# A change to a kernel

A Trainium2 kernel in raw Bass. Each change is traced through the code before it is run; then its result is given, and at the end why.

## The inputs

From the reference program:

~~~python
kernel_name = 'mk_vit_tower_d2_tok_img512_r4_921aa7'
~~~

The reference program's inputs, by name, type and shape:

~~~text
x: float32 [64, 3, 224, 224]
L0_tok_W: float32 [128, 2352]
L0_tok_b: float32 [128]
L0_tok_class_token: float32 [1, 128]
L0_tok_pos_embed: float32 [65, 128]
L0_attn_W_in: float32 [256, 128]
L0_attn_b_in: float32 [256]
L0_attn_W_out: float32 [128, 128]
L0_attn_b_out: float32 [128]
L0_attn_A: float32 [128]
L0_attn_B: float32 [128]
L0_attn_gamma: float32 [128]
L0_attn_beta: float32 [128]
L0_ffn_router_w: float32 [8, 128]
L0_ffn_router_b: float32 [8]
L0_ffn_fc1_w: float32 [8, 512, 128]
L0_ffn_fc1_b: float32 [8, 512]
L0_ffn_fc2_w: float32 [8, 128, 256]
L0_ffn_fc2_b: float32 [8, 128]
L1_attn_W_Q: float32 [128, 128]
L1_attn_b_Q: float32 [128]
L1_attn_W_K: float32 [128, 128]
L1_attn_b_K: float32 [128]
L1_attn_W_V: float32 [128, 128]
L1_attn_b_V: float32 [128]
L1_attn_W_O: float32 [128, 128]
L1_attn_b_O: float32 [128]
L1_ffn_ln1_g: float32 [128]
L1_ffn_ln1_b: float32 [128]
L1_ffn_Wq: float32 [128, 128]
L1_ffn_bq: float32 [128]
L1_ffn_Wk: float32 [128, 128]
L1_ffn_bk: float32 [128]
L1_ffn_Wv: float32 [128, 128]
L1_ffn_bv: float32 [128]
L1_ffn_Wo: float32 [128, 128]
L1_ffn_bo: float32 [128]
L1_ffn_gate_W: float32 [128, 8]
L1_ffn_gate_b: float32 [8]
L1_ffn_W1: float32 [8, 128, 512]
L1_ffn_b1: float32 [8, 512]
L1_ffn_W2: float32 [8, 512, 128]
L1_ffn_b2: float32 [8, 128]
~~~

## The kernel

This version passes the check below. Parts that the changes do not touch are left out, as marked.

~~~python
from contextlib import ExitStack
import concourse.bass as bass
from concourse import mybir
F32 = mybir.dt.float32
I32 = mybir.dt.int32
BF16 = mybir.dt.bfloat16
ALU = mybir.AluOpType
ACT = mybir.ActivationFunctionType
AX = mybir.AxisListType
D = 128
B = 64
S = 65
NP = S - 1
GI = 8
G = B // GI
GT = GI * S
TP = 104
T = GT // TP
NT = G * T
# ... lines 20 to 24 left out
E = 8
TOP = (2, 1)
ET = 128
NE = tuple(-(-((k * B * S + E * (ET - 1)) // ET) // 8) * 8 for k in TOP)
# ... lines 29 to 31 left out
HALF = GI // 2 * S
CAP = B * S + ET
CHOOSE = (12, 6)
SETTLE = 5
EPS = 1e-5
# ... lines 37 to 51 left out
def build_program(nc, d):
    ctx = ExitStack()
    with ctx:
# ... lines 55 to 58 left out
        ps = ctx.enter_context(nc.psum_tensor("ps", [128, 8, 512], F32))
# ... lines 60 to 77 left out
        slot = sb("slot", [TP, 2, NT], I32)
# ... lines 79 to 82 left out
        chose = sb("chose", [TP, 2, NT, E])
        place = sb("place", [TP, 2, NT])
        largest_is, ranked_id, without, pos = (sb(n, [TP, T, E]) for n in ("largest_is", "ranked_id", "without", "pos"))
        lowest = sb("lowest", [TP, T])
        chosen = sb("chosen", [TP, T + 1, E])
        picked = sb("picked", [TP, 2, T, E])
        next_row = sb("next_row", [TP, E])
# ... lines 90 to 110 left out
        keysM, at = carve(at, D, (2, GI, H, S))
        qT, at = carve(at, D, (2, GT))
        vals, at = carve(at, S, (2, GI, H, HA))
# ... lines 114 to 145 left out
        tokT = sb("tokT", [D, GI, S])
# ... lines 147 to 154 left out
        state = sb("state", [D, GI, S])
# ... lines 156 to 167 left out
        def tok_psum(bank, n=T):
            return ps[0:TP, bank:bank + 2, :].rearrange("p a n -> p (a n)")[:, 0:n * D]\
                .rearrange("p (t d) -> p t d", d=D)
        def tok_tile(bank, t):
            return ps[0:TP, bank + t // 4, t % 4 * D:(t % 4 + 1) * D]
        def feat_tile(bank, t):
            k = t // 3
            return ps[:, bank + k, (t - 3 * k) * TP:(t - 3 * k + 1) * TP]
# ... lines 176 to 211 left out
        def stand(eng, sem_, value):
            eng.wait_ge(sem_, value)
            eng.sem_inc(s_stood, 1)
# ... lines 215 to 219 left out
        def norm_means(dve, q, count):
            stats, mv = q["tiles"][0:2]
            stand(dve, q["stats_ready"], count)
# ... lines 223 to 228 left out
        def norm_spread(pool, q, count, eps=None):
            _, mv, spread, rstd = q["tiles"]
            stand(pool, q["mean_ready"], count)
            if eps is None:
                ins = pool.tensor_scalar(spread[:, :], mv[:, :, 1], EPS, None, ALU.add)
            else:
                ins = pool.tensor_tensor(spread[:, :], mv[:, :, 1], eps[:, :], ALU.add)
            ins.then_inc(q["spread_ready"], 1)
            pool.wait_ge(q["spread_ready"], count)
            pool.tensor_tensor(rstd[:, :], spread[:, :], halves[:, :], ALU.pow).then_inc(q["rstd_ready"], 1)
        def norm_apply(dve, q, dst, src, count, r=None):
# ... lines 240 to 244 left out
            for t in range(T):
                last = dve.tensor_scalar(dst[:, t, :], src[:, t, :], mv[:, t, 0:1], rstd[:, t:t + 1],
                                         ALU.subtract, ALU.mult)
            return last
        rs = [{n: sem(f"route{k}_{n}") for n in ("step", "chose", "ranked", "settled")} for k in range(2)]
        s_gap = sem("logit_gaps_ready")
        s_exp = sem("exponentials_ready")
        s_tiles = sem("expert_tiles_ready")
        def steps(eng, emit, first, inner, last):
            for i in range(first[0], first[1]):
                emit(i, i % 2)
            a = first[1]
            with eng.Fori(0, inner // 2) as k:
                for j in range(2):
                    emit(2 * k + (a + j), (a + j) % 2)
            for i in range(a + inner, last):
# ... lines 261 to 267 stand in the diff
                if g >= 2:
                    sp.wait_ge(p1["patch_mm"], g - 1)
                for k, (a, b) in enumerate(PARTS):
                    sp.dma_start(xs[:, par, a:b, :], d["xa"][g, :, a:b, :]).then_inc(x_in[par][k], 16)
                sp.dma_start(xs[0:KR, par, KF, :], d["xr"][g]).then_inc(x_in[par][2], 16)
            emit(0)
            emit(1)
            with sp.Fori(0, 3) as k:
                for par in range(2):
                    g = 2 * k + (2 + par)
                    sp.wait_ge(p1["patch_mm"], g - 1)
# ... lines 279 to 283 left out
        def out_tiles(a, b):
            bank, first = (7, 0) if a < 4 else (6, 4)
            return ps[0:TP, bank, (a - first) * D:(b - first) * D].rearrange("p (t d) -> p t d", d=D)
        def p1_tensor(pe):
# ... lines 288 to 301 left out
            def project(g):
                pe.wait_ge(q["normT_ready"], g + 1)
                pe.wait_ge(q["h_saved"], g + 1)
                for m, bank in ((M_Z, 2), (M_G, 4)):
                    for k, (o, n) in enumerate(SPLIT):
                        last = pe.matmul(ps[:, bank + k, 0:n], mats[:, m, :], xT[:, o:o + n], start=True, stop=True)
                last.then_inc(q["zg_mm"], 1)
            def project_out(g):
                pe.wait_ge(q["state_ready"], GI * g + GI)
# ... lines 311 to 316 left out
            def turn_router(g):
# ... lines 318 to 320 left out
                after(pe, rs[0]["settled"], SETTLE * (g - 1) + 2 if not isinstance(g, int) or g else 0)
# ... lines 322 to 332 left out
            def emit(i, par):
                use = i // 2 + 1 if isinstance(i, int) else None
                full = has(i, 0, G)
                def chunks(a, b):
                    for c in range(a, b):
                        rows_n = 128 if c < KF else KR
                        last = pe.matmul(ps[:, par, :], wp[0:rows_n, c, :], xs[0:rows_n, par, c, :],
                                         start=(c == 0), stop=(c == KF))
                    return last
                def loaded(k):
                    per = 32 if k == 2 else 16
                    if use is not None:
                        pe.wait_ge(x_in[par][k], per * use)
                    else:
                        pe.wait_ge(x_in[par][k], (i - par) * (per // 2) + per)
# ... lines 348 to 359 stand in the diff
                    chunks(5, 6)
                    loaded(1)
                    chunks(6, 10)
                if has(i, 1, G + 1):
                    turn_norm(i - 1)
                if full:
                    chunks(10, 12)
                    loaded(2)
                if has(i, 1, G + 1):
                    project(i - 1)
                if full:
                    chunks(12, 19).then_inc(q["patch_mm"], 1)
# ... lines 372 to 374 left out
                if has(i, 1, G + 1):
                    project_out(i - 1)
                if has(i, 3, G + 3):
                    pe.wait_ge(q["gate_ready"], up_to(i))
                    rank(pe, 0, i - 3, 5)
            steps(pe, emit, P1_FIRST, P1_INNER, P1_LAST)
        def p1_scalar(act):
            q = p1
            def emit(i, par):
                if has(i, 1, G + 1):
                    g = i - 1
                    act.wait_ge(q["tok_turned"], g + 1)
                    act.activation(h_tok[:, bass.ts(g, T), :], tok_psum(2), ACT.Copy).then_inc(q["h_saved"], 1)
                if has(i, 3, G + 3):
# ... lines 389 to 394 left out
                    last = act.activation(xf_all[:, bass.ts(g, T), :], xf[:, :, :], ACT.Copy)
                    last.then_inc(q["xfT_kept"], 1)
                if has(i, 1, G + 1):
# ... lines 398 to 409 left out
            steps(act, emit, P1_FIRST, P1_INNER, P1_LAST)
        def shrink(dve, g):
            q = p1
            n = SHRINK * g
            def then(ins, k):
                ins.then_inc(q["shrink_step"], 1)
                dve.wait_ge(q["shrink_step"], n + k)
            then(dve.tensor_reduce(largest[:, :], y[:, :, :], AX.X, ALU.max, apply_absolute_value=True), 1)
            then(dve.tensor_scalar(largest[:, :], largest[:, :], 1.0, None, ALU.max), 2)
            then(dve.reciprocal(shrunk[:, :], largest[:, :]), 3)
            dve.tensor_tensor(y[:, :, :], y[:, :, :], shrunk[:, :].unsqueeze(2).broadcast_to([TP, T, D]), ALU.mult)
            dve.tensor_scalar(limit[:, :], shrunk[:, :], 2.0 ** 64, 1e12, ALU.mult, ALU.min)
            then(dve.scalar_tensor_tensor(out=eps_shrunk[:, :], in0=shrunk[:, :], scalar=EPS, in1=shrunk[:, :],
                                          op0=ALU.mult, op1=ALU.mult), 4)
            dve.tensor_tensor(limit2[:, :], limit[:, :], limit[:, :], ALU.mult)
            then(dve.tensor_scalar(eps_shrunk2[:, :], eps_shrunk[:, :], 1e-30, None, ALU.max), 5)
        def judge(dve, g):
            q = p1
            mv, rstd = norm_tiles[1][1], norm_tiles[1][3]
            n = SHRINK * g
            dve.wait_ge(n_out["rstd_ready"], 2 * g + 1)
            dve.scalar_tensor_tensor(out=in_range[:, :], in0=mv[:, :, 1], scalar=float(D), in1=limit2[:, :],
                                     op0=ALU.mult, op1=ALU.is_lt).then_inc(q["shrink_step"], 1)
# ... lines 433 to 439 stand in the diff
                dve.wait_ge(q["patch_mm"], g + 1)
                after(dve, q["tok_turned"], g)
                dve.scalar_tensor_tensor(out=tokT[:, :, 1:S],
                                         in0=ps[:, par, :].rearrange("p (a s) -> p a s", s=NP),
                                         scalar=cols[:, C_TOKB:C_TOKB + 1],
                                         in1=posT[:, 1:S].unsqueeze(1).broadcast_to([D, GI, NP]),
                                         op0=ALU.add, op1=ALU.mult).then_inc(q["patch_read"], 1)
            def emit(i, par):
                has1, has2, has3 = has(i, 1, G + 1), has(i, 2, G + 2), has(i, 3, G + 3)
                if has1:
# ... lines 450 to 455 stand in the diff
                    dve.wait_ge(q["xb_ready"], g + 1)
                    for a, b in ((0, 4), (4, 5)):
                        last = dve.tensor_tensor(y[:, a:b, :], out_tiles(a, b), xb[:, a:b, :], ALU.add)
                    last.then_inc(q["out_read"], 1)
                    dve.wait_ge(q["out_read"], g + 1)
                    shrink(dve, g)
                    norm_stats(dve, n_out, y, 2 * g + 1)
                if has1:
                    g = i - 1
                    after(dve, q["norm_turned"], g)
                    after(dve, q["xb_ready"], g)
                    norm_apply(dve, n_in, xn[:, 0], h_tok[:, bass.ts(g, T), :], g + 1).then_inc(q["norm_ready"], 1)
                if has3:
                    g = i - 3
                    dve.wait_ge(q["logit_mm"], g + 1)
                    dve.tensor_tensor(logits[:, bass.ts(g, T), :],
                                      ps[0:TP, 6, 256:256 + T * E].rearrange("p (t e) -> p t e", e=E),
                                      route_b[:, 0:1, :].broadcast_to([TP, T, E]), ALU.add)\
                       .then_inc(q["logit_ready"], 1)
                if has2:
# ... lines 476 to 481 left out
                    dve.tensor_tensor(y[:, :, :], xf[:, :, :],
                                      rows[:, R_GAMMA:R_GAMMA + 1, :].broadcast_to([TP, T, D]), ALU.mult)\
# ... lines 484 to 486 left out
                    ht = h_tok[:, bass.ts(g, T), :]
                    dve.tensor_tensor(ht, y[:, :, :], hb[:, :, :], ALU.add).then_inc(q["h_ready"], 1)
                    stand(dve, q["h_ready"], g + 1)
                    norm_stats(dve, n_out, ht, 2 * g + 2)
                if has3:
                    stand(dve, q["logit_ready"], i - 2)
                if has1:
                    g = i - 1
                    dve.wait_ge(q["zg_mm"], g + 1)
                    for k, (o, n) in enumerate(SPLIT):
                        dve.tensor_scalar(bz[:, o:o + n], ps[:, 2 + k, 0:n], cols[:, C_BZ:C_BZ + 1],
                                          cols[:, C_B:C_B + 1], ALU.add, ALU.mult)
                    dve.wait_ge(q["gate_ready"], g + 1)
                    dve.tensor_scalar(ga[:, :], gate[:, :], cols[:, C_A:C_A + 1], None, ALU.mult)\
# ... lines 501 to 503 left out
                    for b in range(GI):
                        if b == READ_AT and has(i, 0, G):
                            read_patches(i, par)
                        prev = state[:, (b - 1) % GI, :]
                        if b:
                            dve.wait_ge(q["state_ready"], GI * g + b)
                        dve.tensor_tensor(carried[:, :], ga[:, b * S:(b + 1) * S], prev, ALU.mult)\
                           .then_inc(q["carry_ready"], 1)
                        if has3 and 2 * b < CHOOSE[0]:
                            choose(dve, 0, i - 3, 2 * b)
                        dve.wait_ge(q["carry_ready"], GI * g + b + 1)
                        dve.tensor_tensor(state[:, b, :], carried[:, :], bz[:, b * S:(b + 1) * S], ALU.add)\
                           .then_inc(q["state_ready"], 1)
                        if has3 and 2 * b < CHOOSE[0]:
                            choose(dve, 0, i - 3, 2 * b + 1)
                elif has(i, 0, G):
                    read_patches(i, par)
                elif has3:
                    for k in range(CHOOSE[0]):
                        choose(dve, 0, i - 3, k)
# ... lines 524 to 531 stand in the diff
            dve.tensor_copy(next_row[:, :], regions[:, :])
            dve.tensor_copy(maskb[:, :], maskf[:, :])
            dve.tensor_tensor(tokT[:, 0, 0:1], cols[:, C_CLS:C_CLS + 1], posT[:, 0:1], ALU.mult).then_inc(s_const, 1)
            dve.wait_ge(s_const, 1)
            dve.tensor_copy(tokT[:, 1:GI, 0:1], tokT[:, 0:1, 0:1].broadcast_to([D, GI - 1, 1])).then_inc(s_const, 1)
            dve.wait_ge(s_const, 2)
            steps(dve, emit, P1_FIRST, P1_INNER, P1_LAST)
        def p1_gpsimd(pool):
            q = p1
            def emit(i, par):
                if has(i, 1, G + 1):
                    norm_spread(pool, n_in, i)
                if has(i, 4, G + 4):
                    pool.wait_ge(q["xfT_kept"], i - 3)
                    scatter(pool, 0, i - 4, 0)
                if has(i, 2, G + 2):
                    norm_spread(pool, n_out, 2 * (i - 2) + 1, eps_shrunk2)
                if has(i, 1, G + 1):
# ... lines 550 to 552 left out
                    pool.tensor_tensor(xb[:, :, :], xn[:, 0], rows[:, R_BOUT:R_BOUT + 1, :].broadcast_to([TP, T, D]),
                                       ALU.add).then_inc(q["xb_ready"], 1)
                if has(i, 2, G + 2):
                    norm_spread(pool, n_out, 2 * (i - 2) + 2)
                if has(i, 1, G + 1):
                    g = i - 1
                    after(pool, q["h_ready"], g)
                    pool.tensor_tensor(hb[:, :, :], h_tok[:, bass.ts(g, T), :],
                                       rows[:, R_BETA:R_BETA + 1, :].broadcast_to([TP, T, D]),
                                       ALU.add).then_inc(q["hb_ready"], 1)
                if has(i, 4, G + 4):
# ... lines 564 to 566 left out
        def wide(v, n):
            return v.unsqueeze(2).broadcast_to([TP, n, E])
        def choose(dve, layer, g, k):
            q = rs[layer]
            ts = bass.ts(g, T)
            lg = logits[:, ts, :]
            if k:
                (stand if layer == 1 and k == 5 else after)(dve, q["chose"], CHOOSE[layer] * g + k)
            n, of = (0, lg) if k < 5 else (1, without[:, :, :])
            step = k if k < 5 else k - 6
            if k == CHOOSE[layer] - 1:
                both = chose[:, 0, ts, :], chose[:, 1, ts, :]
                if layer == 0:
                    ins = dve.tensor_tensor(chosen[:, 0:T, :], *both, ALU.add)
                else:
                    ins = dve.tensor_copy(chosen[:, 0:T, :], both[0])
            elif k == 5:
                ins = dve.scalar_tensor_tensor(out=without[:, :, :], in0=chose[:, 0, ts, :], scalar=-3e38, in1=lg,
                                               op0=ALU.mult, op1=ALU.add)
            elif step == 0:
                ins = dve.tensor_reduce(top[:, n, ts], of, AX.X, ALU.max)
            elif step == 1:
                ins = dve.tensor_tensor(largest_is[:, :, :], of, wide(top[:, n, ts], T), ALU.is_equal)
            elif step == 2:
                ins = dve.scalar_tensor_tensor(out=ranked_id[:, :, :], in0=largest_is[:, :, :], scalar=-64.0,
                                               in1=ids[:, :].unsqueeze(1).broadcast_to([TP, T, E]),
                                               op0=ALU.mult, op1=ALU.add)
            elif step == 3:
                ins = dve.tensor_reduce(lowest[:, :], ranked_id[:, :, :], AX.X, ALU.min)
            else:
                ins = dve.tensor_tensor(chose[:, n, ts, :], ranked_id[:, :, :], wide(lowest[:, :], T), ALU.is_equal)
            ins.then_inc(q["chose"], 1)
        def rank(pe, layer, g, bank):
            q = rs[layer]
            pe.wait_ge(q["chose"], CHOOSE[layer] * (g + 1))
            pe.matmul(ps[0:TP, bank, 0:(T + 1) * E], later[:, :], chosen[:, :, :].rearrange("p t e -> p (t e)"),
                      start=True, stop=False)
            for t in range(T):
# ... lines 605 to 627 stand in the diff
                pool.indirect_dma_start(out=d["slots"],
                                        out_offset=bass.IndirectOffsetOnAxis(ap=slot[:, k, t:t + 1], axis=0),
                                        in_=xf_all[:, t, :], in_offset=None).then_inc(s_scattered, 16)
        def route_vector(dve, layer):
            q = rs[layer]
            K, N = TOP[layer], NE[layer]
            count = [0]
            def then(ins):
                count[0] += 1
                ins.then_inc(q["step"], 1)
                dve.wait_ge(q["step"], count[0])
            dve.wait_ge(q["settled"], SETTLE * G)
# ... lines 640 to 643 left out
            dve.tensor_copy(tail_row[:, :], next_row[0:1, :])
            then(dve.tensor_tensor(re[4], next_row[:, :], regions[:, :], ALU.subtract))
            then(dve.tensor_scalar(counted_i[:, 0, :], re[4], float(ET - 1), None, ALU.add))
            then(dve.tensor_single_scalar(counted_i[:, 1, :], counted_i[:, 0, :], ET.bit_length() - 1,
                                          ALU.arith_shift_right))
            then(dve.tensor_copy(re[0], counted_i[:, 1, :]))
            then(dve.tensor_tensor_scan(re[1], ones[:, 0:E], re[0], 0.0, ALU.mult, ALU.add))
            ends = re[1][0:1, 0:E - 1].unsqueeze(1).broadcast_to([1, N, E - 1])
            then(dve.tensor_tensor(past[:, 0:N, 0:E - 1], ends,
                                   tile_no[:, 0:N].unsqueeze(2).broadcast_to([1, N, E - 1]), ALU.is_le))
            dve.tensor_tensor(past2[:, 0:N, 0:E - 1], past[:, 0:N, 0:E - 1],
                              re[0][0:1, 0:E - 1].unsqueeze(1).broadcast_to([1, N, E - 1]), ALU.mult)
            then(dve.tensor_reduce(past_n[:, 0, 0:N], past[:, 0:N, 0:E - 1], AX.X, ALU.add))
            dve.tensor_copy(tile_expert[:, 0:N], past_n[:, 0, 0:N])
            then(dve.tensor_reduce(past_n[:, 1, 0:N], past2[:, 0:N, 0:E - 1], AX.X, ALU.add))
            then(dve.tensor_tensor(past_n[:, 2, 0:N], tile_no[:, 0:N], past_n[:, 1, 0:N], ALU.subtract))
            then(dve.tensor_scalar(past_n[:, 3, 0:N], past_n[:, 2, 0:N], float(ET), None, ALU.mult))
            then(dve.scalar_tensor_tensor(out=past_n[:, 1, 0:N], in0=past_n[:, 0, 0:N], scalar=float(CAP),
                                          in1=past_n[:, 3, 0:N], op0=ALU.mult, op1=ALU.add))
            dve.tensor_tensor(tile_row[:, 0:N], past_n[:, 1, 0:N],
                              next_row[0:1, E - 1:E].broadcast_to([1, N]), ALU.min).then_inc(s_tiles, 1)
            then(dve.tensor_tensor(re[2], re[1], re[0], ALU.subtract))
            then(dve.scalar_tensor_tensor(out=re[3], in0=re[2], scalar=float(ET), in1=regions[:, :],
                                          op0=ALU.mult, op1=ALU.subtract))
            for k in range(K):
                then(dve.tensor_tensor(rt[0], chose[:, k, :, :], re[3].unsqueeze(1).broadcast_to([TP, NT, E]), ALU.mult))
                then(dve.tensor_reduce(rv[k], rt[0], AX.X, ALU.add))
                then(dve.tensor_tensor(result_slot[:, k, :], place[:, k, :], rv[k], ALU.add))
            dve.wait_ge(s_exp, layer + 1)
            if layer == 0:
                then(dve.tensor_scalar(rv[6], rv[5], 1.0, None, ALU.add))
                then(dve.reciprocal(weight[:, 0, :], rv[6]))
                then(dve.tensor_tensor(weight[:, 1, :], rv[5], weight[:, 0, :], ALU.mult))
            else:
                then(dve.tensor_reduce(rv[6], rt[4], AX.X, ALU.add))
                then(dve.reciprocal(weight[:, 0, :], rv[6]))
# ... lines 680 to 686 left out
        def route_sync(sp, layer):
            sp.wait_ge(s_tiles, layer + 1)
            sp.wait_ge(s_zero, 1)
            for e in range(E):
                row = sp.value_load(tail_row[0:1, e:e + 1], min_val=e * CAP, max_val=e * CAP + B * S)
                sp.dma_start(d["slots"][bass.ds(row, ET), :], zeros[:, :]).then_inc(s_tails, 16)
# ... lines 693 to 699 left out
        def tiles(eng, emit, layer, start):
            N = NE[layer]
# ... lines 702 to 714 left out
        def expert_of(eng, t):
            return eng.value_load(tile_expert[0:1, bass.ds(t, 1)], min_val=0, max_val=E - 1)
        def experts_sync(sp, layer):
            q = ex
            base = NE[0] * layer
            N = NE[layer]
            up = d[f"up{layer}"]
            results = d[f"results{layer}"]
            def fetch(t, r):
                e = expert_of(sp, t)
                after(sp, q["hid_ready"], t + (base - RING + 1))
                sp.dma_start(up_w[:, r, :], up[bass.ds(e, 1)].squeeze(0)).then_inc(tile_in[r], 16)
            def store(t, r):
                sp.wait_ge(q["out_ready"], t + (base + PACK))
                sp.dma_start(results[bass.ds(t * ET, PACK * ET), :].rearrange("(n p) d -> p n d", p=ET),
# ... lines 730 to 745 left out
        def experts_gpsimd(pool, layer):
            base = NE[0] * layer
            def fetch(t, r):
                row = pool.value_load(tile_row[0:1, bass.ds(t, 1)], min_val=0, max_val=E * CAP - ET)
                after(pool, ex["rows_turned"], t + (base - RING + 1))
                pool.dma_start(rows_in[:, r, :], d["slots"][bass.ds(row, ET), :]).then_inc(rows_at[r], 16)
# ... lines 752 to 756 left out
        def experts_tensor(pe, layer):
# ... lines 758 to 764 left out
            def up(t, r):
# ... lines 766 to 768 left out
                for f in range(4):
                    bank, at = (2 * (f // 2), f % 2) if layer == 0 else (0, f)
                    last = pe.matmul(ps[:, bank + r % 2, at * ET:(at + 1) * ET], up_w[:, r, f * D:(f + 1) * D],
                                     rowsT[:, r % 2, :], start=True, stop=True)
                last.then_inc(q["up_mm"], 1)
            def down(t, r, e):
                pe.wait_ge(q["hid_ready"], t + (base + 1))
                after(pe, q["out_ready"], t + (base - 1))
                for c in range(U):
                    last = pe.matmul(ps[:, 4 + r % 2, 0:D], hid[:, r % 2, c, :],
                                     down_w[:, bass.ds(e, 1), c, :].squeeze(1), start=(c == 0), stop=(c == U - 1))
# ... lines 780 to 812 left out
        def experts_vector(dve, layer):
            q = ex
            base = NE[0] * layer
            def emit(t, r):
# ... lines 817 to 820 left out
                if layer == 0 and within(t + 1, layer):
                    n, r1 = t + 1, (r + 1) % RING
                    dve.wait_ge(q["silu_ready"], n + 1)
                    for c in range(2):
                        last = dve.scalar_tensor_tensor(
                            out=hid[:, r1 % 2, c, :], in0=ps[:, 2 + r1 % 2, c * ET:(c + 1) * ET],
                            scalar=up_w[:, r1, 4 * D + 2 + c:4 * D + 3 + c],
                            in1=silu_h[:, r1 % 2, c * ET:(c + 1) * ET], op0=ALU.add, op1=ALU.mult)
                    last.then_inc(q["hid_ready"], 1)
                if within(t, layer):
# ... lines 831 to 833 left out
                    dve.tensor_tensor(rows_out[:, r, :], ps[:, 4 + r % 2, 0:D],
                                      bias2[:, bass.ds(expert_of(dve, t), 1), :].squeeze(1), ALU.add).then_inc(q["out_ready"], 1)
# ... lines 836 to 839 left out
        def gather(pool, layer, dst, index, signal):
            pool.indirect_dma_start(out=dst, out_offset=None, in_=d[f"results{layer}"],
                                    in_offset=bass.IndirectOffsetOnAxis(ap=index, axis=0)).then_inc(signal, 16)
# ... lines 843 to 847 left out
        def last_vector(dve):
            for g in range(G):
                dve.wait_ge(rows_at[g], 16 * (sum(NE) // RING + T))
                for t in range(g * T, (g + 1) * T):
                    last = dve.scalar_tensor_tensor(out=h_tok[:, t, :], in0=got_all[:, t, :],
                                                    scalar=weight[:, 0, t:t + 1], in1=h_tok[:, t, :],
                                                    op0=ALU.mult, op1=ALU.add)
                last.then_inc(s_last, 1)
        def last_sync(sp):
            for g in range(G):
                sp.wait_ge(s_last, g + 1)
                sp.dma_start(d["out"][:, g * T:(g + 1) * T, :], h_tok[:, g * T:(g + 1) * T, :]).then_inc(s_out, 16)
            sp.wait_ge(s_out, 16 * G)
# ... lines 861 to 866 stand in the diff
               ("stats_ready mean_ready spread_ready rstd_ready norm_ready keysM_ready scores_mm peak_ready "
                "diff_ready prob_ready turn_mm probT_ready av_mm rden_ready o_ready o_turned outT_ready "
                "last_turned last_kept combined index_ready pool_ready y_ready y2_ready ones_ready t_ready t_kept").split()}
        at_["full"] = {j: sem(f"full_{j}") for j in JOBS if j != "gr"}
        at_["empty"] = {j: sem(f"empty_{j}") for j in JOBS if j != "gr"}
        at_["tiles"] = norm_tiles[0]
        fin = {n: sem("fin_" + n) for n in ("stats_ready", "mean_ready", "spread_ready", "rstd_ready")}
        fin["tiles"] = norm_tiles[1]
        def job_group(i, j):
            return i + 1 if j[0] in "tkqv" else i - {"g2": 2, "gr": 3}.get(j, 1)
        def job_list(i, layer):
            return [j for j in JOBS if (layer or j[0] != "g") and has(job_group(i, j), 0, G)]
        def job_bank(j):
            return 5 if j[1] == "1" else 7
        def job_before(i, j, layer):
            def same_bank(i):
                return [k for k in job_list(i, layer) if job_bank(k) == job_bank(j)]
# ... lines 884 to 895 left out
        def img(i, m, r):
            n = GI * i + (m + r)
# ... lines 898 to 903 left out
        def attention_tensor(pe, layer):
# ... lines 905 to 907 left out
            def take(i, j):
                before = job_before(i, j, layer)
                if before and before[0] == "gr":
                    pe.wait_ge(rs[1]["settled"], SETTLE * before[1] + 2)
                elif before:
                    pe.wait_ge(q["empty"][before[0]], before[1] + (1 + (L if before[0][0] != "g" else 0)))
            def job(i, j, par):
# ... lines 915 to 917 left out
                if j == "gr":
                    rank(pe, 1, g, job_bank(j))
# ... lines 920 to 923 left out
                if j[0] == "f":
                    if h == 0:
                        pe.wait_ge(q["outT_ready"], GI * (g + (L + 1)))
                    for t in tiles:
                        last = pe.matmul(ps[0:TP, job_bank(j), t % 4 * D:(t % 4 + 1) * D], outT[:, gp, t * TP:(t + 1) * TP],
                                         mats[:, M + 3, :], start=True, stop=True)
                elif j[0] in "tg" and j != "g2":
# ... lines 931 to 933 left out
                    for t in tiles:
                        last = pe.transpose(ps[:, job_bank(j), t % 4 * TP:(t % 4 + 1) * TP], src[:, t, :], ident[0:TP, 0:TP])
                elif j[0] in "kq":
                    if j == "k0":
                        pe.wait_ge(q["empty"]["t1"], g + (L + 1))
                    last = pe.matmul(ps[:, job_bank(j), 0:HALF], mats[:, M + (j[0] == "k"), :], xT[:, half], start=True, stop=True)
                elif j[0] == "v":
                    for a in range(GI // 2):
                        b = h * (GI // 2) + a
                        last = pe.matmul(ps[0:S, job_bank(j), a * D:(a + 1) * D], xT[:, b * S:(b + 1) * S], mats[:, M + 2, :],
                                         start=True, stop=True)
                else:
                    pe.wait_ge(q["empty"]["g1"], g + 1)
                    for t in range(T):
                        last = pe.matmul(ps[0:TP, job_bank(j), t * E:(t + 1) * E], tT[:, t * TP:(t + 1) * TP],
                                         route_w[:, 1, :], start=True, stop=True)
                last.then_inc(q["full"][j], 1)
            def emit(i, par):
                for m in range(GI):
                    ok, n = img(i, m, 1)
                    if ok:
                        p, b = (m + 1) % 2, (m + 1) % GI
                        gp = par if m + 1 < GI else 1 - par
                        g = i if m + 1 < GI else i + 1
                        if b in (0, GI // 2):
                            pe.wait_ge(q["keysM_ready"], 2 * g + (2 * L + (1 if b == 0 else 2)))
                            pe.wait_ge(q["empty"]["q1"], g + (L + 1))
                        after(pe, q["diff_ready"], n + (N0 - 1))
                        for k in range(2):
                            bank = ps[0:S, 2 * p + k, 0:HALF]
                            if layer == 0:
                                pe.matmul(bank, identb[0:S, 0:S], maskb[:, :], start=True, stop=False)
                            last = pe.matmul(bank, qT[:, gp, b * S:(b + 1) * S],
# ... lines 967 to 969 left out
                    ok, n = img(i, m, -1)
                    if ok:
                        p, b = (m - 1) % 2, (m - 1) % GI
# ... lines 973 to 980 left out
                    ok, n = img(i, m, 0)
                    if ok:
# ... lines 983 to 990 left out
                    ok, n = img(i, m, -1)
                    if ok:
# ... lines 993 to 995 left out
                    ok, n = img(i, m, 0)
                    if ok:
# ... lines 998 to 1000 left out
        def attention_scalar(act, layer):
# ... lines 1002 to 1004 left out
            def job(i, j, par):
# ... lines 1006 to 1012 left out
                if j[0] == "t":
                    last = act.activation(xT[:, tok], ps[:, job_bank(j), 0:nt * TP], ACT.Copy)
                elif j[0] == "k":
                    after(act, q["keysM_ready"], 2 * g + 2 * L)
                    last = act.activation(keysT[:, half], ps[:, job_bank(j), 0:HALF], ACT.Identity, bias=cols[:, C + 1:C + 2])
                elif j[0] == "q":
                    last = act.activation(qT[:, gp, half], ps[:, job_bank(j), 0:HALF], ACT.Identity, bias=cols[:, C:C + 1])
                elif j[0] == "v":
                    last = act.activation(vals[:, gp, 4 * h:4 * h + 4, :, 0:DK],
                                          ps[0:S, job_bank(j), :].rearrange("p (a h k) -> p a h k", a=4, h=H), ACT.Copy)
                else:
                    last = act.activation(tT[:, tok], ps[:, job_bank(j), 0:nt * TP], ACT.Copy)
                    if h:
                        act.activation(xf_all[:, bass.ts(g, T), :], xf[:, :, :], ACT.Copy).then_inc(q["t_kept"], 1)
                last.then_inc(q["empty"][j], 1)
            def emit(i, par):
                for m in range(GI):
                    ok, n = img(i, m, 0)
                    if ok:
# ... lines 1032 to 1034 left out
                    ok, n = img(i, m, -1)
                    if ok:
                        gp = par if m else 1 - par
                        b = (m - 1) % GI
# ... lines 1039 to 1043 left out
                    ok, n = img(i, m, 0)
                    if ok:
                        act.wait_ge(q["last_turned"], n + (N0 + 1))
                        act.activation(probT[:, m % 2, H - 1, :], turned(H - 1), ACT.Copy).then_inc(q["last_kept"], 1)
                    ok, n = img(i, m, 1)
                    if ok:
# ... lines 1050 to 1053 left out
                    for j in job_list(i, layer):
                        if job_slot(j) == m and j[0] in "tkqvg" and j not in ("g2", "gr"):
                            job(i, j, par)
            steps(act, emit, AT_FIRST[layer], AT_INNER, AT_LAST[layer])
        def attention_vector(dve, layer):
            q = at_
            L, N0 = G * layer, B * layer
            def combine(g, gp, k):
                dve.wait_ge(got_in[gp], got_count(g, gp))
                after(dve, q["combined"], 2 * g + k)
                for t in range(T):
                    ht = h_tok[:, bass.ds(g * T + t, 1), :].squeeze(1)
                    last = dve.scalar_tensor_tensor(out=ht, in0=got[:, gp, k, t, :],
# ... lines 1067 to 1072 stand in the diff
                for m in range(GI):
                    ok, n = img(i, m, 1)
                    if ok:
                        p = (m + 1) % 2
                        banks = ps[0:S, 2 * p:2 * p + 2, 0:HALF].rearrange("p a (h s) -> p a h s", s=S)
                        dve.wait_ge(q["scores_mm"], n + (N0 + 1))
                        dve.tensor_reduce(peak[:, p, :].rearrange("p (a h) -> p a h", a=2), banks, AX.X, ALU.max)\
                           .then_inc(q["peak_ready"], 1)
                    ok, n = img(i, m, -1)
                    if ok:
# ... lines 1083 to 1088 stand in the diff
                                          rden[:, :].unsqueeze(2).broadcast_to([S, H, DK]), ALU.mult)\
                           .then_inc(q["o_ready"], 1)
                    ok, n = img(i, m, 1)
                    if ok:
                        dve.wait_ge(q["peak_ready"], n + (N0 + 1))
                        after(dve, q["prob_ready"], n + (N0 - 1))
                        dve.tensor_tensor(diff[:, p, :, :].rearrange("p (a h) s -> p a h s", a=2), banks,
                                          peak[:, p, :].rearrange("p (a h) -> p a h", a=2).unsqueeze(3)
                                          .broadcast_to([S, 2, 4, S]), ALU.subtract).then_inc(q["diff_ready"], 1)
                    if m == 0 and nxt:
                        if layer == 0:
                            stand(dve, q["combined"], 2 * i + 4)
                        norm_sums(dve, q, h_tok[:, bass.ts(i + 1, T), :])
                    if m == 1 and nxt:
                        norm_means(dve, q, i + (L + 2))
                    if m == 2 and nxt:
# ... lines 1105 to 1108 left out
                        norm_apply(dve, q, xn[:, gp], h_tok[:, bass.ts(g, T), :], g + (L + 1)).then_inc(q["norm_ready"], 1)
                    if m == 1 and prv:
# ... lines 1111 to 1114 left out
                        for h, (a, b) in enumerate(((0, 4), (4, 5))):
                            dve.wait_ge(q["full"][f"f{h}"], g + (L + 1))
                            dst = h_tok[:, bass.ds(g * T + a, b - a), :] if layer == 0 else y[:, a:b, :]
                            bank = ps[0:TP, job_bank(f"f{h}"), 0:(b - a) * D].rearrange("p (t d) -> p t d", d=D)
                            dve.tensor_tensor(dst, bank, hb[:, a:b, :], ALU.add).then_inc(q["empty"][f"f{h}"], 1)
                    if m == 3 and prv and layer == 1:
                        g = i - 1
                        dve.wait_ge(q["empty"]["f1"], g + (L + 1))
# ... lines 1123 to 1128 left out
                    if nxt:
                        g = i + 1
                        for h, a, b in KEYS.get(m, ()):
                            if a == 0:
                                dve.wait_ge(q["empty"][f"k{h}"], g + (L + 1))
                                after(dve, q["scores_mm"], GI * (g + (L - 1)))
                            for hd in range(a, b):
                                last = dve.tensor_scalar(
                                    keysM[:, gp, 4 * h:4 * h + 4, hd, :],
                                    keysT[:, h * HALF:(h + 1) * HALF].rearrange("p (a s) -> p a s", s=S),
# ... lines 1139 to 1151 stand in the diff
                        g = i - 2
                        dve.wait_ge(q["full"]["g2"], g + 1)
                        dve.tensor_tensor(logits[:, bass.ts(g, T), :],
                                          ps[0:TP, 7, 0:T * E].rearrange("p (t e) -> p t e", e=E),
                                          route_b[:, 1:2, :].broadcast_to([TP, T, E]), ALU.add)\
                           .then_inc(q["empty"]["g2"], 1)
            if layer == 0:
                combine(0, 0, 0)
                combine(0, 0, 1)
            dve.memset(vals[:, :, :, :, DK:HA].rearrange("p a b h k -> p (a b h) k"), 1.0).then_inc(q["ones_ready"], 1)
            dve.wait_ge(q["ones_ready"], layer + 1)
            steps(dve, emit, AT_FIRST[layer], AT_INNER, AT_LAST[layer])
        def attention_gpsimd(pool, layer):
            q = at_
            L, N0 = G * layer, B * layer
            def fetch_results(g, gp):
                after(pool, q["combined"], 2 * g - 2)
                pool.tensor_copy(slot_now[:, gp, :, :], result_slot[:, :, bass.ds(g * T, T)]).then_inc(q["index_ready"], 1)
                stand(pool, q["index_ready"], g + 1)
# ... lines 1171 to 1173 left out
            def emit(i, par):
                if layer == 0 and has(i + 2, 0, G):
                    fetch_results(i + 2, par)
                if has(i - 1, 0, G):
                    g = i - 1
                    gp = 1 - par
                    after(pool, q["empty"]["f1"], g + L)
                    src = h_tok[:, bass.ts(g, T), :] if layer == 0 else xn[:, gp]
                    row = R_BO0 + layer
                    pool.tensor_tensor(hb[:, :, :], src, rows[:, row:row + 1, :].broadcast_to([TP, T, D]),
                                       ALU.add).then_inc(q["pool_ready"], 1)
                if has(i + 1, 0, G):
                    norm_spread(pool, q, i + (L + 2))
                if has(i - 1, 0, G) and layer == 1:
# ... lines 1188 to 1190 left out
                    pool.tensor_tensor(y[:, :, :], xf[:, :, :], rows[:, R_G1:R_G1 + 1, :].broadcast_to([TP, T, D]),
                                       ALU.mult).then_inc(q["y2_ready"], 1)
                    pool.wait_ge(q["y2_ready"], g + 1)
                    pool.tensor_tensor(xf[:, :, :], y[:, :, :], rows[:, R_B1:R_B1 + 1, :].broadcast_to([TP, T, D]),
                                       ALU.add).then_inc(q["t_ready"], 1)
# ... lines 1196 to 1200 left out
            else:
                for i in range(-1, G + 3):
                    emit(i, i % 2)
                    if has(i - 3, 0, G):
# ... lines 1205 to 1267 left out
        def _(dve):
# ... lines 1269 to 1277 left out
            dve.tensor_copy(next_row[:, :], regions[:, :]).then_inc(s_regions, 1)
# ... lines 1279 to 1287 left out
        def _(pool):
# ... lines 1289 to 1302 left out
            pool.wait_ge(s_scattered, 16 * NT * TOP[0])
# ... lines 1304 to 1310 left out
            pool.wait_ge(s_scattered, 16 * NT * sum(TOP))
# ... lines 1312 to 1314 left out
def kernel(**inputs):
# ... lines 1316 to 1320 left out
    x = f["x"].reshape(G, GI, 3, 8, P, 8, P).transpose(0, 2, 4, 6, 1, 3, 5).reshape(G, KF * 128 + KR, GI * NP)
# ... lines 1322 to 1342 left out
    arrays = {
# ... lines 1344 to 1350 left out
        "rows": np.broadcast_to(rows, (TP, NROW, D)),
        "route_w": np.stack([f["L0_ffn_router_w"].T, f["L1_ffn_gate_W"]], 1),
        "route_b": np.broadcast_to(np.stack([f["L0_ffn_router_b"], f["L1_ffn_gate_b"]]), (TP, 2, E)),
        "bias2_0": np.broadcast_to(f["L0_ffn_fc2_b"], (128, E, D)),
        "bias2_1": np.broadcast_to(f["L1_ffn_b2"], (128, E, D)),
        "tile_no": np.arange(max(NE), dtype=np.float32)[None],
        "mask": mask,
        "regions": np.broadcast_to(CAP * np.arange(E, dtype=np.float32), (TP, E)),
        "ids": np.broadcast_to(np.arange(E, dtype=np.float32), (TP, E)),
# ... lines 1360 to 1376 left out
~~~

## The check

Each version is built for the chip and then run in the instruction-level simulator with its race detector on. The run must end, and the outputs must be finite and agree with the reference within bounds. A version can fail by a data race, a semaphore race, a deadlock, NaN or inf, wrong values, a read of memory that it has not written, or a refusal by the build. The simulator fills memory that was never written with NaN and refuses most reads of bytes that still belong to an earlier tile.

## Change 1, to the kernel above

~~~diff
--- before.py
+++ after.py
@@ -261,7 +261,7 @@
                 emit(i, i % 2)
         def has(i, lo, hi):
             return not isinstance(i, int) or lo <= i < hi
-        P1_FIRST, P1_INNER, P1_LAST = (0, 4), 4, G + 3
+        P1_FIRST, P1_INNER, P1_LAST = (0, 4), 4, G + 4
         def p1_sync(sp):
             def emit(g):
                 par = g % 2
@@ -348,12 +348,11 @@
                 if full:
                     after(pe, q["patch_read"], i - 1)
                     loaded(0)
-                    chunks(0, 1)
-                    chunks(1, 2)
+                    chunks(0, 3)
                 if has(i, 3, G + 3):
                     turn_router(i - 3)
                 if full:
-                    chunks(2, 5)
+                    chunks(3, 5)
                 if has(i, 3, G + 3):
                     router(i - 3)
                 if full:
@@ -433,7 +432,7 @@
             dve.wait_ge(q["shrink_step"], n + 6)
             dve.tensor_tensor(kept[:, :], rstd[:, :], in_range[:, :], ALU.mult).then_inc(q["shrink_step"], 1)
             dve.wait_ge(q["shrink_step"], n + SHRINK)
-        READ_AT = 6
+        READ_AT = 3
         def p1_vector(dve):
             q = p1
             def read_patches(g, par):
@@ -450,6 +449,9 @@
                     g = i - 1
                     stand(dve, q["h_saved"], g + 1)
                     norm_stats(dve, n_in, h_tok[:, bass.ts(g, T), :], g + 1)
+                if has(i, 4, G + 4):
+                    for k in range(SETTLE):
+                        settle(dve, 0, i - 4, 5, k)
                 if has2:
                     g = i - 2
                     dve.wait_ge(q["out_mm"], g + 1)
@@ -524,8 +526,6 @@
                 if has2:
                     g = i - 2
                     norm_apply(dve, n_out, xf, h_tok[:, bass.ts(g, T), :], 2 * g + 2).then_inc(q["xf_ready"], 1)
-                if has3:
-                    settle(dve, 0, i - 3, 5)
             dve.wait_ge(s_in, 16 * len(loads))
             dve.memset(state[:, :, :], 0.0)
             dve.memset(chosen[:, T, :], 0.0)
@@ -605,23 +605,26 @@
                 last = pe.matmul(ps[0:TP, bank, (t + 1) * E:(T + 1) * E], ones[:, :],
                                  chosen[:, t:t + 1, :].broadcast_to([TP, T - t, E]), start=False, stop=(t == T - 1))
             last.then_inc(q["ranked"], 1)
-        def settle(dve, layer, g, bank):
+        def settle(dve, layer, g, bank, k):
             q = rs[layer]
-            K, ts, n = TOP[layer], bass.ts(g, T), SETTLE * g
-            def then(ins, k):
-                ins.then_inc(q["settled"], 1)
-                dve.wait_ge(q["settled"], n + k)
-            dve.wait_ge(q["ranked"], g + 1)
-            then(dve.tensor_tensor(pos[:, :, :], ps[0:TP, bank, 0:T * E].rearrange("p (t e) -> p t e", e=E),
-                                   next_row[:, :].unsqueeze(1).broadcast_to([TP, T, E]), ALU.add), 1)
-            dve.tensor_tensor(next_row[:, :], next_row[:, :], ps[0:TP, bank, T * E:(T + 1) * E], ALU.add)\
-               .then_inc(q["settled"], 1)
-            for k in range(K):
-                last = dve.tensor_tensor(picked[:, k, :, :], pos[:, :, :], chose[:, k, ts, :], ALU.mult)
-            then(last, 3)
-            dve.tensor_reduce(place[:, 0:K, ts], picked[:, 0:K, :, :], AX.X, ALU.add).then_inc(q["settled"], 1)
-            stand(dve, q["settled"], n + 4)
-            dve.tensor_copy(slot[:, 0:K, ts], place[:, 0:K, ts]).then_inc(q["settled"], 1)
+            K, ts = TOP[layer], bass.ts(g, T)
+            if k == 0:
+                dve.wait_ge(q["ranked"], g + 1)
+                ins = dve.tensor_tensor(pos[:, :, :], ps[0:TP, bank, 0:T * E].rearrange("p (t e) -> p t e", e=E),
+                                        next_row[:, :].unsqueeze(1).broadcast_to([TP, T, E]), ALU.add)
+            elif k == 1:
+                dve.wait_ge(q["settled"], SETTLE * g + k)
+                ins = dve.tensor_tensor(next_row[:, :], next_row[:, :], ps[0:TP, bank, T * E:(T + 1) * E], ALU.add)
+            else:
+                (stand if k == 4 else after)(dve, q["settled"], SETTLE * g + k)
+                if k == 2:
+                    for n in range(K):
+                        ins = dve.tensor_tensor(picked[:, n, :, :], pos[:, :, :], chose[:, n, ts, :], ALU.mult)
+                elif k == 3:
+                    ins = dve.tensor_reduce(place[:, 0:K, ts], picked[:, 0:K, :, :], AX.X, ALU.add)
+                else:
+                    ins = dve.tensor_copy(slot[:, 0:K, ts], place[:, 0:K, ts])
+            ins.then_inc(q["settled"], 1)
         def scatter(pool, layer, g, k):
             pool.wait_ge(rs[layer]["settled"], SETTLE * (g + 1))
             for t in range(g * T, (g + 1) * T):
@@ -861,6 +864,7 @@
         JOBS = ("gr", "f0", "f1", "g2", "t0", "t1", "k0", "k1", "q0", "q1", "v0", "v1", "g0", "g1")
         JOB_SLOT = {"f": 1, "g2": 2, "t": 3, "k": 4, "gr": 0, "q": 5, "v": 6, "g": 7}
         KEYS = {5: ((0, 0, 5),), 6: ((0, 5, H), (1, 0, 2)), 7: ((1, 2, H),)}
+        SETTLE_AT = {1: (0, 1), 2: (2,), 3: (3,), 4: (4,)}
         def job_slot(j):
             return JOB_SLOT[j if j in ("g2", "gr") else j[0]]
         at_ = {n: sem("at_" + n) for n in
@@ -1067,6 +1071,16 @@
                                                     scalar=weight[:, k, bass.ds(g * T + t, 1)], in1=ht,
                                                     op0=ALU.mult, op1=ALU.add)
                 last.then_inc(q["combined"], 1)
+            def route_between(i, m):
+                if m == 3 and has(i - 2, 0, G):
+                    stand(dve, q["empty"]["g2"], i - 1)
+                if m >= 3 and has(i - 2, 0, G):
+                    choose(dve, 1, i - 2, m - 3)
+                if m == 0 and has(i - 3, 0, G):
+                    choose(dve, 1, i - 3, GI - 3)
+                if m in SETTLE_AT and has(i - 3, 0, G):
+                    for k in SETTLE_AT[m]:
+                        settle(dve, 1, i - 3, job_bank("gr"), k)
             def emit(i, par):
                 nxt, prv = has(i + 1, 0, G), has(i - 1, 0, G)
                 gp = 1 - par
@@ -1083,6 +1097,9 @@
                         av = ps[0:S, 6, 0:H * HA].rearrange("p (h a) -> p h a", a=HA)
                         dve.wait_ge(q["av_mm"], n + (N0 + 1))
                         dve.reciprocal(rden[:, :], av[:, :, DK]).then_inc(q["rden_ready"], 1)
+                    if layer == 1:
+                        route_between(i, m)
+                    if ok:
                         dve.wait_ge(q["rden_ready"], n + (N0 + 1))
                         after(dve, q["o_turned"], n + (N0 - 1))
                         dve.tensor_tensor(o_tok[:, (m - 1) % 2, :].rearrange("p (h k) -> p h k", h=H), av[:, :, 0:DK],
@@ -1139,13 +1156,6 @@
                                     cols[:, C_HEAD + hd:C_HEAD + hd + 1], None, ALU.mult)
                             if b == H:
                                 last.then_inc(q["keysM_ready"], 1)
-                    if m == 3 and has(i - 2, 0, G) and layer == 1:
-                        g = i - 2
-                        stand(dve, q["empty"]["g2"], g + 1)
-                        for k in range(CHOOSE[1]):
-                            choose(dve, 1, g, k)
-                    if m == 0 and has(i - 3, 0, G) and layer == 1:
-                        settle(dve, 1, i - 3, job_bank("gr"))
                     if m in (3, 4) and layer == 0 and has(i + 2, 0, G):
                         combine(i + 2, par, m - 3)
                     if m == 2 and has(i - 2, 0, G) and layer == 1:
~~~

### Trace

1. The hunks, in order.
- `P1_LAST` goes from G+3 to G+4, so with G = 8 tensor, scalar and vector run i = 0..11 in phase 1.
- PE: `chunks(0, 1)`, `chunks(1, 2)`, `chunks(2, 5)` become `chunks(0, 3)`, `chunks(3, 5)`. Banks 0/1.
- `READ_AT` goes from 6 to 3. It concerns banks 0/1, `tokT`, `patch_read`.
- Layer-0 `settle` moves from the end of vector trip i (group i-3) to early in trip i (group i-4). It concerns bank 5, `ranked`, `settled`, `next_row`, `pos`, `picked`, `place`, `slot`.
- `settle` is split into steps k = 0..4, each with one increment.
- `SETTLE_AT` and `route_between` spread layer 1's `choose` and `settle` over the slots m. Bank 7, `chose`, `chosen`.
- The old layer-1 blocks at m == 3 and m == 0 go.

2. Loop ranges. `steps` emits 0..3, then 4..7 in the `Fori`, then 8..11. For a register i, `has` is true, so i-4 covers 0..3 inside the loop. `has(i, 4, G + 4)` is also true at 8..11, giving groups 4..7. All eight groups settle once. At i = 11 the printed tensor and scalar conditions are false, and vector runs only `settle` of group 7. `route_vector` waits for `SETTLE * G` = 40, which is reached.

3. Step counts inside `settle`. Step 0 raises to 5g+1; step 1 waits 5g+1, raises to 5g+2; step 2 waits 5g+2, and only the last of its K multiplies increments; step 3 waits 5g+3; step 4 stands on 5g+4 and raises to 5g+5. That is five, equal to `SETTLE`. Only vector increments `settled`, so no second source can meet a wait.

4. Could `next_row` be stale? The Trainium skill states that a Vector read after write on the same engine needs a semaphore. Step 0 of group g+1 waits only for `ranked`, but step 2 of group g has already waited 5g+2, which covers step 1's write. Step 1 overwrites `next_row` after waiting for step 0's read. `pos` is read in step 2, and step 3 waits for it. `picked` is read in step 3, and step 4 waits for it. Each reuse is ordered.

5. Layer 0, bank 5. `rank(pe, 0, i - 3, 5)` at the end of PE trip i-1 handles group i-4; vector trip i reads it. `project` writes banks 4 and 5 in PE trip i. The closing wait is in `turn_router(i - 3)`: `after(pe, rs[0]["settled"], SETTLE * (g - 1) + 2 ...)`. For i = 4, g = 1, so it waits for 2: both bank reads of group 0. For i = 10 it waits for 32, group 6. Group 7 has no following PE phase-1 work, and `route_vector` waits for 40. Before that wait PE now runs chunks 0..2, in bank `par`, never 5.

6. Does that wait now form a cycle? Vector trip i first needs `h_saved` i, from scalar's first act in trip i, needing `tok_turned` i. The call that turns tokens is left out; `read_patches(i)` produces its input in trip i, and scalar consumes it at the start of trip i+1, so it must fall after the patch sums of its own trip. It therefore belongs to PE trip i-1 for this value. `settle` then needs `ranked` i-3, also from PE trip i-1, whose `chose` comes from vector trip i-1. Nothing depends on `turn_router(i - 3)`.

7. What ordering did the removed tail give? It held vector until `rank(i-3)` at the end of trip i; now the same wait stands in trip i+1 after one `norm_stats`. Those statistics write `n_in` tiles, whose pool reader had finished when `norm_apply` waited for `rstd`. `chosen` is overwritten by `choose` k = 11 later in that trip, after `ranked` was waited for. The old values are safe.

8. Pool, layer 0. `scatter(pool, 0, i - 4, 0)` in trip i waits for 5(i-3). Vector supplies it in trip i, after `norm_stats` of `n_in` and before `out_mm`. Pool's preceding `norm_spread(n_in, i)` needs only those statistics. Its later results (`xb_ready`, `hb_ready`) are needed after `settle`. For i = 4 it waits for 5, supplied by group 0.

9. `READ_AT = 3`. Vector waits `patch_mm` i+1 at b = 3. It has already passed `gate_ready`, so PE had done `project(i-1)`; only `chunks(12, 19)` remain, and `loaded(2)` precedes them. `project_out`, which waits for all eight states, comes after. No cycle. Token transposes use banks 2 and 3 (`tok_psum(2)`); vector's `bz` reads of those precede b = 0's state add, so reading earlier exposes nothing. At i = 0 the `elif` still reads patches.

10. PE chunks. 0..2, 3..4, 5 and 6..18 are each issued once, start at c = 0. Equivalent.

11. Layer 1 choosing. Slots m = 3..7 of trip i issue k = 0..4 for group i-2; m = 0 of trip i+1 issues k = `GI - 3` = 5 for the same group. Six steps, equal to `CHOOSE[1]`. Logits are written at m == 2, and `stand(dve, q["empty"]["g2"], i - 1)` at m = 3 matches the old g+1. `settle` k = 3, 4 interleaves at m = 3, 4 but touches other buffers and another group's columns of `chose`. Nothing collides.

12. Layer 1 rank. The `gr` job of trip i, slot 0, handles group i-3 and waits `chose` 6(i-2), now completed in vector slot 0 of that same trip, after the reciprocal waiting for `av_mm`. Does PE issue `av` before the job? The job loop is in left-out lines. PE's first img -1 block sets `p, b`, as value products need, and scores precede it; the three-line second block suits the o transposes. Eight lines for that first block suggest the value products, with jobs afterwards. The exact place is unseen, so a cycle remains possible but not shown.

13. Slot 1. Vector issues `settle` k = 0, 1 after the reciprocal, before waiting for `full` f0. `job_bank` puts `f0` and `gr` in bank 7; `take` of `f0` waits `SETTLE * before[1] + 2`, so PE cannot overwrite bank 7 during the read. For i = 9 there is no f job; `g2` in slot 2 takes the same wait. `chosen` for the next group is written only at the next trip's m = 0, after `ranked` was waited for at m = 1.

14. Tail. For i = 9, 10 no image is ok; `route_between` still runs, and `av` is touched only under the same `ok`. Pool's `scatter` of group i-3 follows its `emit(i)` and waits on m = 4 of trip i; vector needs that pool trip's earlier results only. Group 7 finishes at i = 10, the last trip pool also runs.

15. New operands keep the old dtypes, partitions and engines; no buffer is added.

16. Weighing. No fault follows from the printed lines. The riskiest new dependency is `choose` k = 5 feeding `gr` in the same slot 0. Bank 7 is closed by `pe.wait_ge(rs[1]["settled"], SETTLE * before[1] + 2)`, and bank 5 by the `turn_router` wait. The forecast is a pass, with a deadlock in slot 0 as the remaining doubt.

Verdict before the run: it passes the check (chance of passing: 84 in 100).

### Result

The version passed the check.

## Why change 1 passed

A near version failed with a data race:

~~~text
RaceCondition: Single-core race (core 0)
WRITE(next_row) without proper synchronization with prior op READ(next_row) which is DVE instruction #224, but this WRITE is only synchronized with DVE instructions through #218.
Prior Instruction I-9518 : DVE TensorTensor wait:S[route0_ranked]>=R[DVE_tmp_9515] out=[dt.float32@pos_set:[[40, 104], [1, 40]]] in=[dt.float32@ps_set+2560:[[4096, 104], [1, 40]], dt.float32@next_row_set:[[8, 104], [0, 5], [1, 8]]] op=AluOpType.add  update:S[route0_settled]++1
[cut]
~~~

From that version to this one:

~~~diff
--- before.py
+++ after.py
@@ -614,4 +614,5 @@
                                         next_row[:, :].unsqueeze(1).broadcast_to([TP, T, E]), ALU.add)
             elif k == 1:
+                dve.wait_ge(q["settled"], SETTLE * g + k)
                 ins = dve.tensor_tensor(next_row[:, :], next_row[:, :], ps[0:TP, bank, T * E:(T + 1) * E], ALU.add)
             else:
~~~

The easiest place to break is the split `settle`, where `next_row` is read and then overwritten by adjacent Vector instructions. Step k = 0 adds bank 5 to `next_row` into `pos`; step k = 1 writes `next_row`. Between them stands `dve.wait_ge(q["settled"], SETTLE * g + k)`, with k = 1. Step 0's increment makes `settled` 5g+1, so the write cannot begin before that read has completed.

The near version lacks exactly this line. Its message names the prior READ(next_row) as DVE instruction #224, a TensorTensor add from `ps_set+2560` (bank 5, 5 × 512) that updates `route0_settled`: step 0 of layer 0. The WRITE was synchronized only through #218. The writer's own text is cut; the next write of `next_row` after that read is step 1's add, and the wait placed before that add is the only line the repair adds.

The deciding rule comes from the message: the detector does not accept program order alone between a Vector read and a later Vector write of the same bytes; a wait or an explicit drain must cover the read. The skill page states the semaphore need for a same-engine read after write; it does not settle this write-after-read pair on the chip (not run).

The next group's step 0 reads `next_row` safely because step 2 waits for 5g+2, which covers step 1's write.

The trace in hindsight. The forecast was right. Step 4 decided it: "Step 1 overwrites `next_row` after waiting for step 0's read" is what the near version lost, and step 3's values 5g+1 to 5g+5 recount correctly.

Step 11 is false where it says settle k = 3, 4 touches "another group's columns of `chose`": k = 3 reads `picked` and writes `place`, k = 4 copies `place` to `slot`; `chose` is read at k = 2, in slot 2.

Step 16 ranked the slot-0 dependency riskiest, not this wait.

Steps 6 and 12 guessed from left-out PE lines; step 13's i = 9 case leans on the left-out body of `job_before`; step 14 did not see `AT_LAST`. The pass settles the slot-0 deadlock doubt in the simulator.

To carry over. When a Vector sequence is split into separately issued steps, check each buffer that one step reads and the next overwrites for a wait covering the read: the race detector here did not accept the engine's program order.
